# A change to a kernel

A Trainium2 kernel in Tile for eight cores. Each change is traced through the code before it is run; then its result is given, and at the end why.

## The inputs

From the reference program:

~~~python
kernel_name = 'mk_flamingo_gated_d1_seqx_r4_d8b72b'
~~~

The reference program's inputs, by name, type and shape, before any split over the cores:

~~~text
x: bfloat16 [8, 512, 256]
ctx_1024: bfloat16 [8, 1024, 256]
g_xattn: bfloat16 [1]
g_ffn: bfloat16 [1]
L0_xattn_cos: bfloat16 [1024, 32]
L0_xattn_sin: bfloat16 [1024, 32]
L0_xattn_ln_lat_g: bfloat16 [256]
L0_xattn_ln_lat_b: bfloat16 [256]
L0_xattn_ln_ctx_g: bfloat16 [256]
L0_xattn_ln_ctx_b: bfloat16 [256]
L0_xattn_Wq: bfloat16 [256, 1024]
L0_xattn_Wkv: bfloat16 [256, 2048]
L0_xattn_Wo: bfloat16 [1024, 256]
L0_xattn_bo: bfloat16 [256]
L0_ffn_router_w: bfloat16 [64, 256]
L0_ffn_correction_bias: bfloat16 [64]
L0_ffn_up_w: bfloat16 [64, 256, 128]
L0_ffn_down_w: bfloat16 [64, 128, 256]
L0_ffn_shared_up_w: bfloat16 [256, 512]
L0_ffn_shared_down_w: bfloat16 [512, 256]
~~~

## The kernel

This version passes the check below.

~~~python
from contextlib import ExitStack
import concourse.bass as bass
import concourse.tile as tile
from concourse import mybir
from concourse.masks import make_identity
F32 = mybir.dt.float32
BF = mybir.dt.bfloat16
ACT = mybir.ActivationFunctionType
ALU = mybir.AluOpType
AX = mybir.AxisListType
PSUM = bass.MemoryType.PSUM
DRAM = bass.MemoryType.DRAM
CLIP = 11.0
E_LO = 2.789468092868925e-10
EPS = 1e-5
def input_shard_spec():
    b = ("core_a", "core_b", "hbm")
    return {"x": (b, None, None), "ctx_1024": (b, None, None)}
def kernel(tc, ins, outs):
    nc = tc.nc
    V, S, G, T, SY = nc.vector, nc.scalar, nc.gpsimd, nc.tensor, nc.sync
    out = outs[0]
    def after(ins_, dep):
        tc.add_manual_dep(ins_.ins, dep.ins.name,
                          mybir.DependencyInfo(mybir.DependencyClass.Sync, mybir.DependencyReason.DATA),
                          reason="pace the load")
    es = ExitStack()
    con = es.enter_context(tc.tile_pool(name="con", bufs=1))
    pp = es.enter_context(tc.tile_pool(name="pp", bufs=2, space=PSUM))
    dr = es.enter_context(tc.tile_pool(name="dr", bufs=1, space=DRAM))
    eb = ExitStack()
    pb = eb.enter_context(tc.tile_pool(name="pb", bufs=1, side="right"))
    wb = eb.enter_context(tc.tile_pool(name="wb", bufs=2, side="right"))
    ea = ExitStack()
    pa = ea.enter_context(tc.tile_pool(name="pa", bufs=1))
    wa = ea.enter_context(tc.tile_pool(name="wa", bufs=2))
    idf = con.tile([128, 128], F32, name="idf")
    idb = con.tile([128, 128], BF, name="idb")
    make_identity(nc, idf[:])
    G.tensor_copy(idb[:], idf[:])
    mhalf = con.tile([128, 4], F32, name="mhalf")
    V.memset(mhalf[:], -0.5)
    warm = con.tile([128, 2], F32, name="warm")
    S.activation(warm[:], mhalf[:, 0:2], ACT.Exp)
    sgn = con.tile([128, 1], F32, name="sgn")
    for r in range(4):
        V.memset(sgn[r * 32:(r + 1) * 32, :], -1.0 if r % 2 == 0 else 1.0)
    ctx = pa.tile([128, 8, 256], BF, name="ctx")
    x = pa.tile([128, 4, 256], BF, name="x")
    wkv = pa.tile([128, 2, 2048], BF, name="wkv")
    wq = pa.tile([128, 2, 1024], BF, name="wq")
    wo = con.tile([128, 8, 256], BF, name="wo")
    cs = pa.tile([128, 2, 8, 32], BF, name="cs")
    lnp = pa.tile([128, 4, 2], BF, name="lnp")
    gts = con.tile([128, 2], BF, name="gts")
    bo = pa.tile([128, 256], BF, name="bo")
    rw = con.tile([64, 256], BF, name="rw")
    cbias = con.tile([128, 64], BF, name="cbias")
    upw = con.tile([128, 64, 2, 128], BF, name="upw")
    dnw = con.tile([128, 64, 256], BF, name="dnw")
    suw = con.tile([128, 2, 512], BF, name="suw")
    sdw = con.tile([128, 4, 256], BF, name="sdw")
    cin = ins["ctx_1024"][0, :, :].rearrange("(p i) d -> p i d", i=8)
    for c in range(4):
        SY.dma_start(out=ctx[:, 2 * c:2 * c + 2, :], in_=cin[:, 2 * c:2 * c + 2, :])
    S.dma_start(out=cs[:, 0], in_=ins["L0_xattn_cos"][:, :].rearrange("(p i) d -> p i d", i=8))
    S.dma_start(out=cs[:, 1], in_=ins["L0_xattn_sin"][:, :].rearrange("(p i) d -> p i d", i=8))
    S.dma_start(out=x[:], in_=ins["x"][0, :, :].rearrange("(p i) d -> p i d", i=4))
    for j, nm in enumerate(("ln_ctx_g", "ln_ctx_b", "ln_lat_g", "ln_lat_b")):
        G.dma_start(out=lnp[:, j, :], in_=ins["L0_xattn_" + nm][:].rearrange("(p h) -> p h", h=2))
    wkvv = ins["L0_xattn_Wkv"][:, :].rearrange("(p h) c -> p h c", h=2)
    wqv = ins["L0_xattn_Wq"][:, :].rearrange("(p h) c -> p h c", h=2)
    SY.dma_start(out=wkv[:, :, 0:512], in_=wkvv[:, :, 0:512])
    SY.dma_start(out=wq[:, :, 0:512], in_=wqv[:, :, 0:512])
    SY.dma_start(out=wkv[:, :, 1024:1536], in_=wkvv[:, :, 1024:1536])
    SY.dma_start(out=wkv[:, :, 512:1024], in_=wkvv[:, :, 512:1024])
    SY.dma_start(out=wkv[:, :, 1536:2048], in_=wkvv[:, :, 1536:2048])
    SY.dma_start(out=wq[:, :, 512:1024], in_=wqv[:, :, 512:1024])
    SY.dma_start(out=gts[:, 0:1], in_=ins["g_xattn"][None, :].to_broadcast([128, 1]))
    SY.dma_start(out=gts[:, 1:2], in_=ins["g_ffn"][None, :].to_broadcast([128, 1]))
    SY.dma_start(out=bo[:], in_=ins["L0_xattn_bo"][None, :].to_broadcast([128, 256]))
    def late_loads():
        SY.dma_start(out=cbias[:], in_=ins["L0_ffn_correction_bias"][None, :].to_broadcast([128, 64]))
        SY.dma_start(out=rw[:], in_=ins["L0_ffn_router_w"][:, :])
        SY.dma_start(out=wo[:], in_=ins["L0_xattn_Wo"][:, :].rearrange("(k p) c -> p k c", p=128))
        SY.dma_start(out=suw[:], in_=ins["L0_ffn_shared_up_w"][:, :].rearrange("(p h) c -> p h c", h=2))
        SY.dma_start(out=sdw[:], in_=ins["L0_ffn_shared_down_w"][:, :].rearrange("(k p) c -> p k c", p=128))
    def load_experts(c, dep):
        e0 = c * 8
        a = G.dma_start(out=upw[:, e0:e0 + 8],
                        in_=ins["L0_ffn_up_w"][e0:e0 + 8].rearrange("e (p h) c -> p e h c", h=2))
        b = G.dma_start(out=dnw[:, e0:e0 + 8], in_=ins["L0_ffn_down_w"][e0:e0 + 8].rearrange("e p c -> p e c"))
        after(a, dep)
        after(b, dep)
    def ln_stats(pool, src, tiles, nm):
        n = len(tiles)
        st = pool.tile([128, n, 6], F32, name=nm + "st")
        mv = pool.tile([128, n, 2], F32, name=nm + "mv")
        for k, i in enumerate(tiles):
            V.bn_stats(st[:, k, :], src[:, i, :])
        for k in range(n):
            V.bn_aggr(mv[:, k, :], st[:, k, :])
        return mv
    ln32 = pa.tile([128, 4, 2], F32, name="ln32")
    chat = pa.tile([128, 8, 256], BF, name="chat")
    ctxT = pa.tile([128, 2, 1024], BF, name="ctxT")
    latT = pa.tile([128, 2, 512], BF, name="latT")
    cs4 = pa.tile([128, 2, 8, 4, 32], BF, name="cs4")
    for c in range(2):
        for r in range(4):
            S.copy(cs4[:, c, :, r, :], cs[:, c])
    csT = pa.tile([128, 2, 1024], BF, name="csT")
    def cs_half(c, half):
        pt = pp.tile([128, 512], BF, name="pt", tag="gen")
        for i in range(4):
            T.transpose(pt[:, i * 128:(i + 1) * 128], cs4[:, c, half * 4 + i].rearrange("p r d -> p (r d)"), idb[:])
        dst = csT[:, c, half * 512:(half + 1) * 512]
        if c == 0:
            S.copy(dst, pt[:])
        else:
            S.activation(dst, pt[:], ACT.Identity, scale=sgn[:, 0:1])
    for q in range(4):
        tl = (2 * q, 2 * q + 1)
        mv = ln_stats(pa, ctx, tl, f"c{q}")
        ve = pa.tile([128, 2], F32, name=f"cve{q}")
        V.tensor_scalar(ve[:], mv[:, :, 1], EPS, None, ALU.add)
        rs = pa.tile([128, 2], F32, name=f"crs{q}")
        G.tensor_tensor(rs[:], ve[:], mhalf[:, 0:2], ALU.pow)
        if q == 0:
            V.tensor_copy(ln32[:], lnp[:])
        for k, i in enumerate(tl):
            V.tensor_scalar(chat[:, i, :], ctx[:, i, :], mv[:, k, 0:1], rs[:, k:k + 1], ALU.subtract, ALU.mult)
        pt = pp.tile([128, 2, 256], BF, name="pt", tag="gen")
        for h in range(2):
            for k, i in enumerate(tl):
                T.transpose(pt[:, h, k * 128:(k + 1) * 128], chat[:, i, h::2], idb[:])
            S.activation(ctxT[:, h, q * 256:(q + 1) * 256], pt[:, h, :], ACT.Identity,
                         bias=ln32[:, 1, h:h + 1], scale=ln32[:, 0, h:h + 1])
    mv = ln_stats(pa, x, range(4), "x")
    ve = pa.tile([128, 4], F32, name="xve")
    V.tensor_scalar(ve[:], mv[:, :, 1], 1.0 + EPS, EPS * EPS, ALU.mult, ALU.add)
    rs = pa.tile([128, 4], F32, name="xrs")
    G.tensor_tensor(rs[:], ve[:], mhalf[:], ALU.pow)
    xhat = pa.tile([128, 4, 256], BF, name="xhat")
    for i in range(4):
        V.tensor_scalar(xhat[:, i, :], x[:, i, :], mv[:, i, 0:1], rs[:, i:i + 1], ALU.subtract, ALU.mult)
    def lat_half(h):
        pt = pp.tile([128, 512], BF, name="pt", tag="gen")
        for i in range(4):
            T.transpose(pt[:, i * 128:(i + 1) * 128], xhat[:, i, h::2], idb[:])
        S.activation(latT[:, h, :], pt[:], ACT.Identity, bias=ln32[:, 3, h:h + 1], scale=ln32[:, 2, h:h + 1])
    th = con.tile([128, 2], F32, name="th")
    vv = pb.tile([128, 8, 16, 65], BF, name="vv")
    G.memset(vv[:, :, :, 64:65], 1.0)
    kT = pb.tile([128, 8, 1024], BF, name="kT")
    qT = pb.tile([128, 8, 512], BF, name="qT")
    attnT = [con.tile([128, 8, 256], BF, name=f"attnT{i}") for i in range(2)]
    from concourse.mybir import EngineType as ET
    es.enter_context(tc.manual_schedule(engines={ET.PE, ET.Activation, ET.DVE}))
    rot = [0]
    def ptile(nm):
        rot[0] += 1
        if rot[0] % 3 == 0:
            return pp.tile([128, 512], F32, name=nm, tag="y", bufs=1)
        return pp.tile([128, 512], F32, name=nm, tag="gen")
    def vpiece(c, st):
        pv = ptile("pv")
        for h in range(2):
            T.matmul(pv[:], ctxT[:, h, st * 128:(st + 1) * 128], wkv[:, h, 1024 + c * 512:1024 + (c + 1) * 512],
                     start=(h == 0), stop=(h == 1))
        dst = vv[:, st, c * 8:(c + 1) * 8, 0:64]
        s_ = pv[:].rearrange("p (a b) -> p a b", b=64)
        if st % 2 == 0:
            S.copy(dst, s_)
        else:
            V.tensor_copy(dst, s_)
    krs = {}
    def kpiece(p, c):
        if c == 0:
            krs[p] = wa.tile([128, 1024], BF, name="kr")
        kr = krs[p]
        pk = ptile("pk")
        for h in range(2):
            T.matmul(pk[:], wkv[:, h, p * 128:(p + 1) * 128], ctxT[:, h, c * 512:(c + 1) * 512],
                     start=(h == 0), stop=(h == 1))
        S.copy(kr[:, c * 512:(c + 1) * 512], pk[:])
        if c == 1:
            ks = wa.tile([128, 1024], BF, name="ks")
            krs[p] = (kr, ks)
            for b in range(4):
                o = b ^ 1
                SY.dma_start(out=ks[b * 32:(b + 1) * 32, :], in_=kr[o * 32:(o + 1) * 32, :])
    def qpiece(p, hf):
        pq = ptile("pq") if hf == 0 else pp.tile([128, 512], F32, name="pq", tag="gen")
        n0 = hf * 256
        for h in range(2):
            T.matmul(pq[:, 0:256], wq[:, h, p * 128:(p + 1) * 128], latT[:, h, n0:n0 + 256], start=(h == 0), stop=(h == 1))
        V.tensor_copy(qT[:, p, n0:n0 + 256], pq[:, 0:256])
    def rope1(p):
        t1 = wa.tile([128, 1024], BF, name="t1")
        V.tensor_tensor(t1[:], krs[p][0][:], csT[:, 0, :], ALU.mult)
        krs[p] = (t1, krs[p][1])
    def rope2(p):
        t1, ks = krs[p]
        t2 = wa.tile([128, 1024], BF, name="t2")
        dep = V.tensor_tensor(t2[:], ks[:], csT[:, 1, :], ALU.mult)
        load_experts(p, dep)
        V.tensor_tensor(kT[:, p, :], t1[:], t2[:], ALU.add)
    sc_, pe_, pc_, av_, at_ = {}, {}, {}, {}, {}
    def dec(g):
        return g // 32, (g // 4) % 8, g % 4
    def qk(g):
        hf, p, u = dec(g)
        sc = pp.tile([128, 2, 2, 256], F32, name="sc", tag="sc")
        for s2 in range(2):
            st = 2 * u + s2
            for hh in range(2):
                a = hh * 64
                T.matmul(sc[:, hh, s2, :], kT[a:a + 64, p, st * 128:(st + 1) * 128],
                         qT[a:a + 64, p, hf * 256:hf * 256 + 256], start=True, stop=True)
        pe = wb.tile([128, 2, 2, 256], BF, name="pe", bufs=3)
        S.activation(pe[:], sc[:], ACT.Exp, bias=-CLIP, scale=0.125)
        pe_[g] = pe
    def clip(g):
        pc = wb.tile([128, 2, 2, 256], BF, name="pc", bufs=4)
        V.tensor_scalar(pc[:], pe_.pop(g)[:], 1.0, E_LO, ALU.min, ALU.max)
        pc_[g] = pc
    def avm(g):
        hf, p, u = dec(g)
        if u == 0:
            av_[0] = pp.tile([128, 2, 2, 65], F32, name="av", tag="av", bufs=1)
        av, pc = av_[0], pc_.pop(g)
        for s2 in range(2):
            for hh in range(2):
                for nt in range(2):
                    T.matmul(av[:, hh, nt, :], pc[:, hh, s2, nt * 128:(nt + 1) * 128],
                             vv[:, 2 * u + s2, 2 * p + hh, :], start=(u + s2 + hh + nt == 0),
                             stop=(u == 3 and s2 == 1), skip_group_check=True)
        if u == 3:
            rc = wb.tile([128, 2, 2, 1], F32, name="rc")
            V.reciprocal(rc[:], av[:, :, :, 64:65])
            attn = wb.tile([128, 2, 2, 64], BF, name="attn")
            V.tensor_tensor(attn[:].rearrange("p n h d -> p h n d"), av[:, :, :, 0:64],
                            rc[:].to_broadcast([128, 2, 2, 64]), ALU.mult)
            at_[g] = attn
    def fin(g):
        hf, p, u = dec(g)
        attn = at_.pop(g)
        pt = pp.tile([128, 256], BF, name="pta", tag="gen")
        for nt in range(2):
            T.transpose(pt[:, nt * 128:(nt + 1) * 128], attn[:, nt].rearrange("p h d -> p (h d)"), idb[:])
        V.tensor_copy(attnT[hf][:, p, :], pt[:])
    kpiece(0, 0)
    kpiece(0, 1)
    kpiece(1, 0)
    kpiece(1, 1)
    for c in range(2):
        for half in range(2):
            cs_half(c, half)
    rope1(0)
    lat_half(0)
    lat_half(1)
    vpiece(0, 0)
    vpiece(0, 1)
    qpiece(0, 0)
    vpiece(0, 2)
    rope2(0)
    vpiece(0, 3)
    late_loads()
    S.activation(th[:], gts[:], ACT.Tanh)
    xb = con.tile([128, 4, 256], F32, name="xb")
    def make_xb():
        tbo = pa.tile([128, 256], F32, name="tbo")
        V.tensor_scalar(tbo[:], bo[:], th[:, 0:1], None, ALU.mult)
        V.tensor_tensor(xb[:], x[:], tbo[:].unsqueeze(1).to_broadcast([128, 4, 256]), ALU.add)
    fills = {}
    def put(slot, *fs):
        fills.setdefault(slot, []).extend(fs)
    put(0, lambda: vpiece(0, 4), lambda: rope1(1), lambda: vpiece(0, 5))
    put(1, lambda: vpiece(0, 6), lambda: qpiece(1, 0), lambda: rope2(1))
    put(2, lambda: vpiece(0, 7))
    for p in range(2, 8):
        s0 = 4 * (p - 2) + (1 if p == 2 else 0)
        put(s0, lambda p=p: kpiece(p, 0))
        put(s0 + 1, lambda p=p: kpiece(p, 1))
        put(s0 + 2, lambda p=p: qpiece(p, 0), lambda p=p: rope1(p))
        put(4 * p - 2, lambda p=p: rope2(p))
    for i, s0 in enumerate((3, 7, 7, 11, 11, 15, 15, 19)):
        put(s0, lambda i=i: vpiece(1, i))
    for p in range(8):
        put(25 + p, lambda p=p: qpiece(p, 1))
    put(27, make_xb)
    x1 = con.tile([128, 4, 256], F32, name="x1")
    rT = con.tile([128, 2, 64], F32, name="rT")
    xTb = [con.tile([128, 2, 256], BF, name=f"xTb{i}") for i in range(2)]
    cBs = {}
    def trans(hf, pool, pf):
        if hf == 0:
            rwf = pf.tile([64, 256], F32, name="rwf")
            V.tensor_copy(rwf[:], rw[:])
            pt = pp.tile([128, 2, 64], F32, name="ptr", tag="gen")
            for h in range(2):
                T.transpose(pt[:, h, :], rwf[:, h::2], idf[0:64, 0:64])
            V.tensor_copy(rT[:], pt[:])
        mv1 = pf.tile([128, 2, 2], F32, name=f"mv1{hf}")
        st1 = pf.tile([128, 2, 6], F32, name=f"st1{hf}")
        vt = pf.tile([128, 2], F32, name=f"vt{hf}")
        frs = pf.tile([128, 2], F32, name=f"frs{hf}")
        po = [None, None]
        def wo_(nt):
            po[nt] = pp.tile([128, 256], F32, name="po", tag="gen")
            for k in range(8):
                T.matmul(po[nt][:], attnT[hf][:, k, nt * 128:(nt + 1) * 128], wo[:, k, :], start=(k == 0), stop=(k == 7))
        def x1_(nt):
            V.scalar_tensor_tensor(x1[:, 2 * hf + nt, :], po[nt][:], th[:, 0:1], xb[:, 2 * hf + nt, :], ALU.mult, ALU.add)
        def bn_(nt):
            V.bn_stats(st1[:, nt, :], x1[:, 2 * hf + nt, :])
        wo_(0)
        yield
        x1_(0)
        wo_(1)
        yield
        bn_(0)
        x1_(1)
        yield
        V.bn_aggr(mv1[:, 0, :], st1[:, 0, :])
        bn_(1)
        V.bn_aggr(mv1[:, 1, :], st1[:, 1, :])
        V.tensor_scalar(vt[:], mv1[:, :, 1], EPS, None, ALU.add)
        G.tensor_tensor(frs[:], vt[:], mhalf[:, 0:2], ALU.pow)
        yield
        xn = pf.tile([128, 2, 256], F32, name="xn", tag="xn")
        for i in range(2):
            V.tensor_scalar(xn[:, i, :], x1[:, 2 * hf + i, :], mv1[:, i, 0:1], frs[:, i:i + 1],
                            ALU.subtract, ALU.mult)
        yield
        xTf = pf.tile([128, 2, 256], F32, name="xTf", tag="xTf")
        pt = pp.tile([128, 2, 256], F32, name="ptf", tag="gen")
        for h in range(2):
            for i in range(2):
                T.transpose(pt[:, h, i * 128:(i + 1) * 128], xn[:, i, h::2], idf[:])
        yield
        S.copy(xTf[:], pt[:])
        V.tensor_copy(xTb[hf][:], pt[:])
        yield
        plg = pp.tile([128, 2, 64], F32, name="plg", tag="gen")
        for i in range(2):
            for h in range(2):
                T.matmul(plg[:, i, :], xTf[:, h, i * 128:(i + 1) * 128], rT[:, h, :], start=(h == 0), stop=(h == 1))
        tl = lambda n, *sh, dt=F32: pf.tile([128, *sh], dt, name=n, tag="r_" + n)
        sco = tl("sco", 2, 64)
        S.activation(sco[:], plg[:], ACT.Exp, scale=-1.0)
        yield
        sfc = tl("sfc", 2, 64)
        V.tensor_scalar(sco[:], sco[:], 1.0, None, ALU.add)
        V.reciprocal(sco[:, 0, :], sco[:, 0, :])
        yield
        V.reciprocal(sco[:, 1, :], sco[:, 1, :])
        V.tensor_tensor(sfc[:], sco[:], cbias[:].unsqueeze(1).to_broadcast([128, 2, 64]), ALU.add)
        yield
        a = sfc[:].rearrange("p i (g e) -> p (i g) e", e=8)
        t8 = tl("t8", 16, 8)
        for k in range(16):
            V.max(t8[:, k, :], a[:, k, :])
            if k % 6 == 5:
                yield
        gs = tl("gs", 2, 8)
        V.tensor_tensor(gs[:].rearrange("p i g -> p (i g)"), t8[:, :, 0], t8[:, :, 1], ALU.add)
        g8 = tl("g8", 2, 8)
        yield
        for i in range(2):
            V.max(g8[:, i, :], gs[:, i, :])
        gm = tl("gm", 2, 8)
        V.tensor_tensor(gm[:], gs[:], g8[:, :, 3:4].to_broadcast([128, 2, 8]), ALU.is_ge)
        yield
        msk = tl("msk", 2, 64)
        V.tensor_tensor(msk[:].rearrange("p i (g e) -> p (i g) e", e=8), a,
                        gm[:].rearrange("p i g -> p (i g)").unsqueeze(2).to_broadcast([128, 16, 8]), ALU.mult)
        m8, rp = tl("m8", 2, 8), tl("rep", 2, 64)
        for i in range(2):
            V.max(m8[:, i, :], msk[:, i, :])
        yield
        for i in range(2):
            V.match_replace(rp[:, i, :], m8[:, i, :], msk[:, i, :], -1e30)
        w = tl("w", 2, 64)
        V.tensor_tensor(w[:], rp[:], msk[:], ALU.is_lt)
        yield
        V.tensor_tensor(w[:], w[:], sco[:], ALU.mult)
        ws = tl("ws", 2)
        V.tensor_reduce(ws[:], w[:], AX.X, ALU.add)
        yield
        V.tensor_scalar(ws[:], ws[:], 1e-20, 0.4, ALU.add, ALU.mult)
        wr = tl("wr", 2, 1)
        V.reciprocal(wr[:, :, 0], ws[:])
        cmb = tl("cmb", 2, 64, dt=BF)
        V.tensor_tensor(cmb[:], w[:], wr[:].to_broadcast([128, 2, 64]), ALU.mult)
        yield
        pc = pp.tile([64, 256], BF, name="pcT", tag="gen")
        for i in range(2):
            T.transpose(pc[:, i * 128:(i + 1) * 128], cmb[:, i, :], idb[:])
        yield
        cT = con.tile([64, 256], BF, name=f"cT{hf}")
        V.tensor_copy(cT[:], pc[:])
        cd = dr.tile([64, 256], BF, name=f"cd{hf}")
        SY.dma_start(out=cd[:], in_=cT[:])
        cB = pool.tile([128, 64, 256], BF, name=f"cB{hf}")
        cBs[hf] = cB
        for c in range(8):
            SY.dma_start(out=cB[:, c * 8:(c + 1) * 8, :],
                         in_=cd[c * 8:(c + 1) * 8, :].unsqueeze(0).to_broadcast([128, 8, 256]))
    NE = 68
    class Ffn:
        def __init__(self, hf, work, blocks, tag, ytag, lag):
            self.hf, self.work, self.blocks, self.tag, self.lag = hf, work, blocks, tag, lag
            self.y = pp.tile([128, 2, 256], F32, name=f"y{hf}", tag=ytag, bufs=1)
            self.j = 0
            self.hs = {}
        def up(self, j):
            hf, bl = self.hf, self.blocks[j]
            n = len(bl)
            sc = pp.tile([128, n, 256], F32, name=f"u{hf}", tag=self.tag)
            for k, b in enumerate(bl):
                for h in range(2):
                    wt = suw[:, h, b * 128:(b + 1) * 128] if b < 4 else upw[:, b - 4, h, :]
                    T.matmul(sc[:, k, :], wt, xTb[hf][:, h, :], start=(h == 0), stop=(h == 1))
            r = self.work.tile([128, n, 256], BF, name=f"r{hf}")
            S.activation(r[:], sc[:], ACT.Relu)
            hh = self.work.tile([128, n, 256], BF, name=f"hh{hf}")
            if bl[0] < 4:
                V.tensor_tensor(hh[:], r[:], r[:], ALU.mult)
            else:
                q = self.work.tile([128, n, 256], BF, name=f"q{hf}")
                V.tensor_tensor(q[:], r[:], r[:], ALU.mult)
                V.tensor_tensor(hh[:], q[:], cBs[hf][:, bl[0] - 4:bl[0] - 4 + n, :], ALU.mult)
            self.hs[j] = hh
        def down(self, j):
            hh = self.hs.pop(j)
            for k, b in enumerate(self.blocks[j]):
                wt = sdw[:, b, :] if b < 4 else dnw[:, b - 4, :]
                for i in range(2):
                    T.matmul(self.y[:, i, :], hh[:, k, i * 128:(i + 1) * 128], wt,
                             start=(b == 0 and i == 0), stop=(b == NE - 1), skip_group_check=True)
        def step(self):
            nj = len(self.blocks)
            j = self.j
            if j >= nj + self.lag:
                return False
            if j < nj:
                self.up(j)
            if j >= self.lag:
                self.down(j - self.lag)
            self.j += 1
            return True
        def finish(self):
            while self.step():
                pass
            hf = self.hf
            yo = con.tile([128, 512], BF, name=f"yo{hf}")
            V.scalar_tensor_tensor(yo[:], self.y[:].rearrange("p a b -> p (a b)"), th[:, 1:2],
                                   x1[:, 2 * hf:2 * hf + 2, :].rearrange("p a b -> p (a b)"), ALU.mult, ALU.add)
            return yo
    def emit(hf, yo, ev):
        with tc.collective(replica_groups=[list(range(8))], shared_outs=[ev[:]], sems=1) as cc:
            (recv,) = cc.sems
            inc = cc.remote_dma_broadcast_einops(ev[:], yo[:], remote_sem=recv, repeat="R p f -> S p R f")
            cc.wait_inc(recv, inc, acquire=[ev[:]])
        SY.dma_start(out=out[:, :, :].rearrange("r (p i) d -> p r (i d)", i=4)[:, :, hf * 512:(hf + 1) * 512],
                     in_=ev[:])
    LAG = 2
    st = {}
    seqA = {}
    for s in (45, 49):
        seqA[s] = 1
    for s in range(57, 64):
        seqA[s] = 1
    for g in range(64):
        if g == 34:
            ea.close()
            ef = ExitStack()
            pf = ef.enter_context(tc.tile_pool(name="pf", bufs=1, reuse_waits="tile"))
            wf = ef.enter_context(tc.tile_pool(name="wf", bufs=3, reuse_waits="tile"))
            st["t"] = trans(0, pf, pf)
        qk(g)
        if g >= 1:
            clip(g - 1)
        for f in fills.get(g, ()):
            f()
        if g >= LAG:
            avm(g - LAG)
            if g % 4 == 2 and g > 4:
                fin(g - LAG - 1)
        if g >= 35 and st["t"]:
            next(st["t"], None)
        for _ in range(seqA.get(g, 0)):
            if "f" not in st:
                st["f"] = Ffn(0, wf, [[2 * j, 2 * j + 1] for j in range(34)], "gen", "y", 2)
            st["f"].step()
    fA = st["f"]
    clip(63)
    avm(62)
    fA.step()
    avm(63)
    fA.step()
    fin(63)
    eb.close()
    eg = ExitStack()
    pg = eg.enter_context(tc.tile_pool(name="pg", bufs=1, side="right", reuse_waits="tile"))
    wg = eg.enter_context(tc.tile_pool(name="wg", bufs=3, side="right", reuse_waits="tile"))
    for _ in trans(1, pg, pf):
        fA.step()
    yoA = fA.finish()
    evA = pg.tile([128, 8, 512], BF, name="evA", tag="ev")
    emit(0, yoA, evA)
    bl = [list(range(4 * j, 4 * j + 4)) for j in range(16)] + [[64, 65], [66], [67]]
    fB = Ffn(1, wg, bl, "sc", "av", 2)
    yoB = fB.finish()
    evB = pg.tile([128, 8, 512], BF, name="evB", tag="ev")
    emit(1, yoB, evB)
    eg.close()
    ef.close()
    es.close()
~~~

## The check

Each version is built for the chip and then run in the instruction-level simulator with its race detector on. The run must end, and the outputs must be finite and agree with the reference within bounds. A version can fail by a data race, a semaphore race, a deadlock, NaN or inf, wrong values, a read of memory that it has not written, or a refusal by the build. The simulator fills memory that was never written with NaN and refuses most reads of bytes that still belong to an earlier tile. Tile gives a tile its slot at its first write; tiles of one tag take their slots in the order in which the code first writes them, while other ready work may be reordered; a deadlock over slots is found when the kernel is built.

## Change 1, to the kernel above

~~~diff
--- before.py
+++ after.py
@@ -42,6 +42,9 @@
     V.memset(mhalf[:], -0.5)
     warm = con.tile([128, 2], F32, name="warm")
     S.activation(warm[:], mhalf[:, 0:2], ACT.Exp)
+    kT = pb.tile([128, 8, 1024], BF, name="kT")
+    zw = kT[:, 0, 0:512]
+    V.memset(zw, 0.0)
     sgn = con.tile([128, 1], F32, name="sgn")
     for r in range(4):
         V.memset(sgn[r * 32:(r + 1) * 32, :], -1.0 if r % 2 == 0 else 1.0)
@@ -92,6 +95,8 @@
         b = G.dma_start(out=dnw[:, e0:e0 + 8], in_=ins["L0_ffn_down_w"][e0:e0 + 8].rearrange("e p c -> p e c"))
         after(a, dep)
         after(b, dep)
+    from concourse.mybir import EngineType as ET
+    es.enter_context(tc.manual_schedule(engines={ET.PE, ET.Activation, ET.DVE}))
     def ln_stats(pool, src, tiles, nm):
         n = len(tiles)
         st = pool.tile([128, n, 6], F32, name=nm + "st")
@@ -116,34 +121,43 @@
             T.transpose(pt[:, i * 128:(i + 1) * 128], cs4[:, c, half * 4 + i].rearrange("p r d -> p (r d)"), idb[:])
         dst = csT[:, c, half * 512:(half + 1) * 512]
         if c == 0:
-            S.copy(dst, pt[:])
+            V.tensor_copy(dst, pt[:])
         else:
             S.activation(dst, pt[:], ACT.Identity, scale=sgn[:, 0:1])
-    for q in range(4):
-        tl = (2 * q, 2 * q + 1)
-        mv = ln_stats(pa, ctx, tl, f"c{q}")
+    lst = {}
+    def stats(q):
+        mv = ln_stats(pa, ctx, (2 * q, 2 * q + 1), f"c{q}")
         ve = pa.tile([128, 2], F32, name=f"cve{q}")
         V.tensor_scalar(ve[:], mv[:, :, 1], EPS, None, ALU.add)
         rs = pa.tile([128, 2], F32, name=f"crs{q}")
         G.tensor_tensor(rs[:], ve[:], mhalf[:, 0:2], ALU.pow)
-        if q == 0:
-            V.tensor_copy(ln32[:], lnp[:])
-        for k, i in enumerate(tl):
+        lst[q] = (mv, rs)
+    def hat(q):
+        mv, rs = lst[q]
+        for k in range(2):
+            i = 2 * q + k
             V.tensor_scalar(chat[:, i, :], ctx[:, i, :], mv[:, k, 0:1], rs[:, k:k + 1], ALU.subtract, ALU.mult)
+    def ctx_tr(q):
         pt = pp.tile([128, 2, 256], BF, name="pt", tag="gen")
         for h in range(2):
-            for k, i in enumerate(tl):
-                T.transpose(pt[:, h, k * 128:(k + 1) * 128], chat[:, i, h::2], idb[:])
+            for k in range(2):
+                T.transpose(pt[:, h, k * 128:(k + 1) * 128], chat[:, 2 * q + k, h::2], idb[:])
+        for h in range(2):
             S.activation(ctxT[:, h, q * 256:(q + 1) * 256], pt[:, h, :], ACT.Identity,
                          bias=ln32[:, 1, h:h + 1], scale=ln32[:, 0, h:h + 1])
-    mv = ln_stats(pa, x, range(4), "x")
-    ve = pa.tile([128, 4], F32, name="xve")
-    V.tensor_scalar(ve[:], mv[:, :, 1], 1.0 + EPS, EPS * EPS, ALU.mult, ALU.add)
-    rs = pa.tile([128, 4], F32, name="xrs")
-    G.tensor_tensor(rs[:], ve[:], mhalf[:], ALU.pow)
+    xst = {}
+    def x_stats():
+        mv = ln_stats(pa, x, range(4), "x")
+        ve = pa.tile([128, 4], F32, name="xve")
+        V.tensor_scalar(ve[:], mv[:, :, 1], 1.0 + EPS, EPS * EPS, ALU.mult, ALU.add)
+        rs = pa.tile([128, 4], F32, name="xrs")
+        G.tensor_tensor(rs[:], ve[:], mhalf[:], ALU.pow)
+        xst[0] = (mv, rs)
     xhat = pa.tile([128, 4, 256], BF, name="xhat")
-    for i in range(4):
-        V.tensor_scalar(xhat[:, i, :], x[:, i, :], mv[:, i, 0:1], rs[:, i:i + 1], ALU.subtract, ALU.mult)
+    def x_hat():
+        mv, rs = xst[0]
+        for i in range(4):
+            V.tensor_scalar(xhat[:, i, :], x[:, i, :], mv[:, i, 0:1], rs[:, i:i + 1], ALU.subtract, ALU.mult)
     def lat_half(h):
         pt = pp.tile([128, 512], BF, name="pt", tag="gen")
         for i in range(4):
@@ -152,11 +166,8 @@
     th = con.tile([128, 2], F32, name="th")
     vv = pb.tile([128, 8, 16, 65], BF, name="vv")
     G.memset(vv[:, :, :, 64:65], 1.0)
-    kT = pb.tile([128, 8, 1024], BF, name="kT")
     qT = pb.tile([128, 8, 512], BF, name="qT")
     attnT = [con.tile([128, 8, 256], BF, name=f"attnT{i}") for i in range(2)]
-    from concourse.mybir import EngineType as ET
-    es.enter_context(tc.manual_schedule(engines={ET.PE, ET.Activation, ET.DVE}))
     rot = [0]
     def ptile(nm):
         rot[0] += 1
@@ -187,9 +198,9 @@
         if c == 1:
             ks = wa.tile([128, 1024], BF, name="ks")
             krs[p] = (kr, ks)
-            for b in range(4):
-                o = b ^ 1
-                SY.dma_start(out=ks[b * 32:(b + 1) * 32, :], in_=kr[o * 32:(o + 1) * 32, :])
+            kv_, sv_ = (t[:].rearrange("(a h d) c -> h a d c", a=2, h=2) for t in (kr, ks))
+            for h in range(2):
+                SY.dma_start(out=sv_[h], in_=kv_[1 - h])
     def qpiece(p, hf):
         pq = ptile("pq") if hf == 0 else pp.tile([128, 512], F32, name="pq", tag="gen")
         n0 = hf * 256
@@ -250,14 +261,34 @@
         for nt in range(2):
             T.transpose(pt[:, nt * 128:(nt + 1) * 128], attn[:, nt].rearrange("p h d -> p (h d)"), idb[:])
         V.tensor_copy(attnT[hf][:, p, :], pt[:])
+    pz = pp.tile([128, 512], F32, name="pz", tag="y", bufs=1)
+    for i in range(9):
+        T.matmul(pz[:], zw[:, 0:128], zw, start=True, stop=True)
+    S.copy(ln32[:, 0:2], lnp[:, 0:2])
+    stats(0)
+    stats(1)
+    hat(0)
+    ctx_tr(0)
+    stats(2)
+    hat(1)
+    ctx_tr(1)
     kpiece(0, 0)
+    stats(3)
+    hat(2)
+    ctx_tr(2)
+    hat(3)
+    ctx_tr(3)
     kpiece(0, 1)
+    x_stats()
+    S.copy(ln32[:, 2:4], lnp[:, 2:4])
+    cs_half(0, 0)
+    cs_half(0, 1)
     kpiece(1, 0)
+    cs_half(1, 0)
+    cs_half(1, 1)
     kpiece(1, 1)
-    for c in range(2):
-        for half in range(2):
-            cs_half(c, half)
     rope1(0)
+    x_hat()
     lat_half(0)
     lat_half(1)
     vpiece(0, 0)
@@ -409,33 +440,35 @@
             SY.dma_start(out=cB[:, c * 8:(c + 1) * 8, :],
                          in_=cd[c * 8:(c + 1) * 8, :].unsqueeze(0).to_broadcast([128, 8, 256]))
     NE = 68
+    pools = {}
     class Ffn:
-        def __init__(self, hf, work, blocks, tag, ytag, lag):
-            self.hf, self.work, self.blocks, self.tag, self.lag = hf, work, blocks, tag, lag
+        def __init__(self, hf, steps, ytag, lag):
+            self.hf, self.blocks, self.lag = hf, steps, lag
             self.y = pp.tile([128, 2, 256], F32, name=f"y{hf}", tag=ytag, bufs=1)
             self.j = 0
             self.hs = {}
         def up(self, j):
-            hf, bl = self.hf, self.blocks[j]
+            hf, (bl, tag, pool) = self.hf, self.blocks[j]
+            work = pools[pool]
             n = len(bl)
-            sc = pp.tile([128, n, 256], F32, name=f"u{hf}", tag=self.tag)
+            sc = pp.tile([128, n, 256], F32, name=f"u{hf}", tag=tag)
             for k, b in enumerate(bl):
                 for h in range(2):
                     wt = suw[:, h, b * 128:(b + 1) * 128] if b < 4 else upw[:, b - 4, h, :]
                     T.matmul(sc[:, k, :], wt, xTb[hf][:, h, :], start=(h == 0), stop=(h == 1))
-            r = self.work.tile([128, n, 256], BF, name=f"r{hf}")
+            r = work.tile([128, n, 256], BF, name="r")
             S.activation(r[:], sc[:], ACT.Relu)
-            hh = self.work.tile([128, n, 256], BF, name=f"hh{hf}")
+            hh = work.tile([128, n, 256], BF, name="hh")
             if bl[0] < 4:
                 V.tensor_tensor(hh[:], r[:], r[:], ALU.mult)
             else:
-                q = self.work.tile([128, n, 256], BF, name=f"q{hf}")
+                q = work.tile([128, n, 256], BF, name="q")
                 V.tensor_tensor(q[:], r[:], r[:], ALU.mult)
                 V.tensor_tensor(hh[:], q[:], cBs[hf][:, bl[0] - 4:bl[0] - 4 + n, :], ALU.mult)
             self.hs[j] = hh
         def down(self, j):
             hh = self.hs.pop(j)
-            for k, b in enumerate(self.blocks[j]):
+            for k, b in enumerate(self.blocks[j][0]):
                 wt = sdw[:, b, :] if b < 4 else dnw[:, b - 4, :]
                 for i in range(2):
                     T.matmul(self.y[:, i, :], hh[:, k, i * 128:(i + 1) * 128], wt,
@@ -479,6 +512,7 @@
             ef = ExitStack()
             pf = ef.enter_context(tc.tile_pool(name="pf", bufs=1, reuse_waits="tile"))
             wf = ef.enter_context(tc.tile_pool(name="wf", bufs=3, reuse_waits="tile"))
+            pools["f"] = wf
             st["t"] = trans(0, pf, pf)
         qk(g)
         if g >= 1:
@@ -493,12 +527,12 @@
             next(st["t"], None)
         for _ in range(seqA.get(g, 0)):
             if "f" not in st:
-                st["f"] = Ffn(0, wf, [[2 * j, 2 * j + 1] for j in range(34)], "gen", "y", 2)
+                st["f"] = Ffn(0, [([2 * j, 2 * j + 1], "gen", "f") for j in range(10)]
+                              + [(list(range(b, min(b + 4, NE))), "sc", "g") for b in range(20, NE, 4)], "y", 2)
             st["f"].step()
     fA = st["f"]
     clip(63)
     avm(62)
-    fA.step()
     avm(63)
     fA.step()
     fin(63)
@@ -506,13 +540,15 @@
     eg = ExitStack()
     pg = eg.enter_context(tc.tile_pool(name="pg", bufs=1, side="right", reuse_waits="tile"))
     wg = eg.enter_context(tc.tile_pool(name="wg", bufs=3, side="right", reuse_waits="tile"))
-    for _ in trans(1, pg, pf):
-        fA.step()
+    pools["g"] = wg
+    for k, _ in enumerate(trans(1, pg, pf)):
+        if k % 2 == 0:
+            fA.step()
     yoA = fA.finish()
     evA = pg.tile([128, 8, 512], BF, name="evA", tag="ev")
     emit(0, yoA, evA)
     bl = [list(range(4 * j, 4 * j + 4)) for j in range(16)] + [[64, 65], [66], [67]]
-    fB = Ffn(1, wg, bl, "sc", "av", 2)
+    fB = Ffn(1, [(b, "sc", "g") for b in bl], "av", 2)
     yoB = fB.finish()
     evB = pg.tile([128, 8, 512], BF, name="evB", tag="ev")
     emit(1, yoB, evB)
~~~

### Trace

1. Hunks in order.
 - `kT` moves up; `zw = kT[:, 0, 0:512]` is zeroed by VectorE.
 - `manual_schedule` for PE, ACT and DVE is entered before the LayerNorm code.
 - `cs_half` with c==0 copies on VectorE.
 - The context loop becomes `stats`, `hat`, `ctx_tr`; the x part becomes `x_stats`, `x_hat`.
 - The four `ks` swap DMAs become two, over `"(a h d) c -> h a d c"` views.
 - Nine warm-up matmuls go into `pz` (tag "y", bufs=1); the prologue is reordered, with `ln32` written by two `S.copy` calls.
 - `Ffn` takes (blocks, tag, pool) steps, with `pools` filled later; the tail drops one `fA.step()` and steps on even trips of `trans(1)`.

2. Warm-up. `V.memset(zw, 0.0)` writes `kT[:, 0, 0:512]`. The matmul takes `zw[:, 0:128]` (K=128, M=128) and `zw` (N=512), giving 512 fp32, which is one bank. Does the later `kT` write collide? `rope2(0)` writes `kT[:, 0, :]` under the same tile name, so Tile orders it after these reads, and `qk(0)` reads only after it. All nine matmuls have `start=True`, and nothing reads `pz`.

3. PSUM slots. "gen" has 2 banks, "y" 1, "sc" 2 slots of 4096 bytes (4 banks), "av" 1: 8 in all. `pz` precedes the third `ptile`, made by `kpiece(1, 0)` and also tagged "y". PE runs in code order, so the slot frees. The last `ptile` user is `qpiece(7, 0)` at slot 22, before `fA.y` is made at g=45. The banks suffice.

4. Manual order. `stats(0)` ends with a GpSimd pow; `hat(0)` on VectorE waits for it. Could GpSimd be waiting on something later? The pow needs only `ve` and `mhalf`, and expert loads wait for `rope2`, which comes after all pows in code. ACT order is `cs4` copies, `S.copy(ln32[:, 0:2], ...)`, then the `ctx_tr` activations; the copies wait only on DMAs. Every edge points backward in the code, so no cycle appears.

5. First reads. `ctx_tr(q)` reads `ln32[:, 0]` and `[:, 1]`, written by the first copy with matching shape [128,2,2]. `kpiece(0, 0)` reads `ctxT` columns 0..511, written by `ctx_tr(0)` and `ctx_tr(1)`. `kpiece(0, 1)` reads 512..1023, written by q=2 and 3, both earlier. `lat_half` reads `ln32[:, 2:4]` after the second copy and `xhat` after `x_hat()`. `rope1(0)` reads `csT[:, 0]` after `cs_half(0, 0)` and `cs_half(0, 1)`. The VectorE copy of a BF16 PSUM tile to SBUF is a legal read. Every producer precedes its reader.

6. Ffn. fA has 10 steps of two blocks (0..19) and `range(20, 68, 4)`, 12 steps of four (20..67): 22 steps. The g loop gives 9 steps (45, 49, 57..63), j=0..8; one step after `avm(63)` gives j=9, the last using pool "f". j=10 needs `pools["g"]`, set before the loop over `trans(1)`. A u0 tile in "sc" has 4×256×4 = 4096 bytes, the existing slot size.
 Does `hh` with bufs=3 block? At `up(j)`, `hh` of j-2, j-1 and j are live: three, and `down(j-2)` follows. fB starts after `finish()` has drained fA. Block 20 reads `cBs[0][:, 16:20]`, inside 64. The last step holds b=67, so `stop` is met. Nothing fails here.

7. Space. `wg` tags r, hh, q are 3 bufs × 2 KiB each, as r1, hh1, q1 were; `kT` only changes its place within `pb`. No growth.

8. The swap DMA.
 `kv_, sv_ = (t[:].rearrange("(a h d) c -> h a d c", a=2, h=2) for t in (kr, ks))`
 `SY.dma_start(out=sv_[h], in_=kv_[1 - h])`
 `kr` and `ks` are [128, 1024] BF16 in SBUF. With d=32, `sv_[h]` has shape [2, 32, 1024]: a steps 64 partitions, d steps one partition, c steps one element. Read flat, h=0 means ks 0..31 and 64..95 from kr 32..63 and 96..127, and h=1 the reverse; that is the removed `b ^ 1` swap.
 Is the pattern addressable by the queue? Dim 0 is a, and dim 1 steps whole partitions. The Trainium skill's DMA page says that an SBUF-side pattern whose non-leading dim steps whole partitions builds and runs but mis-addresses, because descriptor generation takes the partition from dim 0 only and applies later steps inside that partition's row. Its exemption, a destination walked through a shape register, is not used here, and the source has the same shape.

9. Following that addressing for p=0, h=0. The source touches partitions 32 and 96 only, and d=0..31 steps one row (2048 bytes) along the partition: 32 × 2048 = 65536 bytes, of which 2048 belong to `kr`. The other 63488 bytes belong to whatever follows in that partition. The destination likewise writes partitions 0 and 64 over 64 KiB, 62 KiB of it beyond `ks`. h=1 reads partitions 0 and 64 and writes 32 and 96.
 So only partitions 0, 32, 64, 96 of `ks` are filled, and 124 are never written by this DMA. The neighbours are not fixed by the printed lines, but a 64 KiB run past `kr` leaves the tile for certain.

10. Does a wait or a later write repair it? `rope2(0)` runs `V.tensor_tensor(t2[:], ks[:], csT[:, 1, :], ALU.mult)` over all 128 partitions. No other line writes `ks`. Semaphores only order the DMA; they do not move its bytes. The removed form used one partition dim per transfer (`ks[b * 32:(b + 1) * 32, :]`) and had no such step. If the simulator instead reads the pattern flat, step 8's mapping is the right swap and the kernel passes; the printed lines do not settle how it does so.

11. Weighing. Steps 2 to 7 close on named lines. Steps 8 to 10 leave one fault, met at the first `kpiece(0, 1)` on any schedule: the swap DMA reads outside `kr`, and `rope2(0)` then reads `ks` partitions never written. An access out of bounds or an unwritten read is met before any output can be compared; stray writes racing with neighbouring tiles rank second, a refusal by the build third. The forecast is a failed memory read, with real doubt over whether the simulator follows the flat reading.

Verdict before the run: it reads memory that it has not written, or goes out of bounds (chance of passing: 42 in 100).

### Result

The version read memory that it had not written, or went out of bounds.

~~~text
concourse.bass_interp.WorkerFailure: Worker process crashed during simulation: 1 (exit code 1), 2 (exit code 1), 3 (exit code 1), 4 (exit code 1), 5 (exit code 1), 6 (exit code 1), 7 (exit code 1), 8 (exit code 1)
Worker 1 raised ValueError: kr_249: access pattern [[65536, 2], [1, 32768]] at element offset 32768, with 2-byte elements, spans bytes [0, 65536) of each partition, counted from the tensor's first byte there, but the tensor's bytes there are [0, 2048). On trn2 a run past the end does not wrap into the next partition: it lands on whatever is allocated after the tensor in the same one. Keep the access inside the tensor, or allocate one tensor that covers the whole range
(The other workers' errors are in this exception's `raised`, and on stderr.)
~~~

## Trying a fix

Steps 8 and 9 found it: `kr_249` at element offset 32768 is `kv_[1]`, read for h=0, and its run of 32768 elements is step 9's 65536 bytes against 2048 in the tensor. Each transfer must step partitions in dim 0 only; two cannot cover the swap, so four return.

~~~diff
--- before.py
+++ after.py
@@ -199,7 +199,7 @@
             ks = wa.tile([128, 1024], BF, name="ks")
             krs[p] = (kr, ks)
-            kv_, sv_ = (t[:].rearrange("(a h d) c -> h a d c", a=2, h=2) for t in (kr, ks))
-            for h in range(2):
-                SY.dma_start(out=sv_[h], in_=kv_[1 - h])
+            for b in range(4):
+                o = b ^ 1
+                SY.dma_start(out=ks[b * 32:(b + 1) * 32, :], in_=kr[o * 32:(o + 1) * 32, :])
     def qpiece(p, hf):
         pq = ptile("pq") if hf == 0 else pp.tile([128, 512], F32, name="pq", tag="gen")
~~~

Each transfer now covers 32 partitions of 2048 bytes, inside `kr` and `ks`, and the four destinations fill all 128 partitions before `rope2` reads them. No space is added. The reordered prologue, the `pz` warm-up and the `Ffn` steps that mix pools run past this point for the first time, so a slot deadlock or a race there could still show. Steps 2 to 7 found none, which makes a pass likely. Chance of passing: 87 in 100.

The patched version passed the check.

The run confirms that the build, the race detector and the comparison accept the whole patched version, which was not run on a chip. The patch cures the fault and gives up the halving of the swap DMAs, four in place of two. The other hunks passed together; none was tested alone. The forecast's "a slot deadlock" could hardly still show: such a deadlock is found at the build, which the failing version had passed, and the patch changes no slot. Nor was the `pz` warm-up new to this run: TensorE's order puts its nine matmuls before those of `kpiece(0, 1)`, so they had run before the first version stopped.

## Why change 1 failed

An SBUF side of a DMA takes its partitions from dim 0 of the pattern alone, and a later dim is a step along the same partition. The message says for trn2 that a run past the tensor's end stays in the same partition, and the Trainium skill's DMA page gives the rule about dim 0. Before the change, each of the four transfers had one block of 32 partitions as dim 0, so no later dim left its row.

A chip would be harmed too: the skill page gives, as measured on trn2, that such a DMA runs and reads or writes whatever is allocated after the tensor in the same partition. That this kernel does so on a chip is not run.

The trace in hindsight. Step 8 decided it, and step 9's count holds. One phrase is too wide: step 4's "which comes after all pows in code" holds for the pows of `stats` and `x_stats`, but `trans` issues its `frs` pows after the last `rope2`. They too wait only on earlier work, so the step's finding of no cycle stands, as the pass of the patched version bears out.

The first result settles the doubt left in steps 10 and 11: the simulator does not take the flat reading. The stop comes at the DMA's source, before `rope2(0)` reads `ks`.

To carry over. When several SBUF DMAs over partition blocks are folded into one by a rearranged view, check that only dim 0 of each SBUF side steps partitions; a later dim stepping a row runs on along the same partition, except in a destination walked through a shape register.
